# Attention schedule rework: unit 2's rotary add moved to VectorE, last units' transposes reordered, bias adds and down-weight loads shifted

A Trainium2 kernel in raw Bass, reviewed for correctness before it was run.

## The reference

~~~python
import numpy as np
import jax
import jax.numpy as jnp
def _softmax(x, axis=-1):
    return jax.nn.softmax(x, axis=axis)
def _gelu(x):
    return jax.nn.gelu(x, approximate=True)
def _silu(x):
    return jax.nn.silu(x)
def _sigmoid(x):
    return jax.nn.sigmoid(x)
def _layernorm(x, axis=-1, eps=1e-05):
    m = jnp.mean(x, axis=axis, keepdims=True)
    v = jnp.var(x, axis=axis, keepdims=True)
    return (x - m) / jnp.sqrt(v + eps)
def _scatter_add(tgt, idx, src, axis=0):
    return tgt.at[idx].add(src)
def _segment_sum(src, seg, n):
    return jax.ops.segment_sum(src, seg, n)
kernel_name = 'mk_seq_postln_d1_jaxref_r8_41ce86'
def setup_inputs(seed: int=0):
    np.random.seed(seed)
    _w = jnp.asarray
    def _L0_attn_setup():
        import jax, jax.numpy as jnp
        import numpy as np
        HEADS = 16
        DIM_HEAD = 64
        B, T, C = (4, 256, 128)
        def apply_rope(x):
            d = x.shape[-1]
            seq_len = x.shape[1]
            inv_freq = 1.0 / 10000.0 ** (jnp.arange(0, d, 2, dtype=jnp.float32) / d)
            pos = jnp.arange(seq_len, dtype=jnp.float32)
            ang = pos[:, None] * inv_freq[None, :]
            sin = jnp.sin(ang)[None]
            cos = jnp.cos(ang)[None]
            x1, x2 = (x[..., 0::2], x[..., 1::2])
            rot = jnp.stack([x1 * cos - x2 * sin, x1 * sin + x2 * cos], axis=-1)
            return rot.reshape(x.shape)
        key = jax.random.key(seed)
        ks = jax.random.split(key, 6)
        inner = HEADS * DIM_HEAD
        w = 0.02
        return {'x': jax.random.normal(ks[0], (B, T, C), dtype=jnp.float32), 'Wq': jax.random.normal(ks[1], (C, inner), dtype=jnp.float32) * w, 'Wk': jax.random.normal(ks[2], (C, inner), dtype=jnp.float32) * w, 'Wv': jax.random.normal(ks[3], (C, inner), dtype=jnp.float32) * w, 'Wo': jax.random.normal(ks[4], (inner, C), dtype=jnp.float32) * w, 'bo': jnp.zeros((C,), dtype=jnp.float32)}
    _L0_attn_in = _L0_attn_setup()
    def _L0_ffn_setup():
        import jax, jax.numpy as jnp
        import numpy as np
        B, S, H, E, K, I = (4, 256, 128, 8, 2, 512)
        GATE_EPS = 1e-06
        LN_EPS = 1e-05
        key = jax.random.key(seed)
        k0, k1, k2, k3 = jax.random.split(key, 4)
        x = jax.random.normal(k0, (B, S, H), jnp.float32)
        gate_w = jax.random.normal(k1, (E, H), jnp.float32) * np.float32(np.sqrt(2.0 / (H + E)))
        expert_bias = jnp.zeros((E,), jnp.float32)
        w_up = jax.random.normal(k2, (E, I, H), jnp.float32) * np.float32(np.sqrt(2.0 / (H + I)))
        w_down = jax.random.normal(k3, (E, H, I), jnp.float32) * np.float32(np.sqrt(2.0 / (H + I)))
        return {'x': x, 'gate_w': gate_w, 'expert_bias': expert_bias, 'w_up': w_up, 'w_down': w_down}
    _L0_ffn_in = _L0_ffn_setup()
    _d = {'L0_attn_x': _L0_attn_in['x'], 'L0_attn_Wq': _L0_attn_in['Wq'], 'L0_attn_Wk': _L0_attn_in['Wk'], 'L0_attn_Wv': _L0_attn_in['Wv'], 'L0_attn_Wo': _L0_attn_in['Wo'], 'L0_attn_bo': _L0_attn_in['bo'], 'L0_ffn_gate_w': _L0_ffn_in['gate_w'], 'L0_ffn_expert_bias': _L0_ffn_in['expert_bias'], 'L0_ffn_w_up': _L0_ffn_in['w_up'], 'L0_ffn_w_down': _L0_ffn_in['w_down']}
    _x0 = _d['L0_attn_x']
    _d['L0_attn_x'] = jax.random.normal(jax.random.fold_in(jax.random.key(seed), 1), (8, 512, 128), dtype=_x0.dtype)
    del _x0
    return _d
def reference(L0_attn_x, L0_attn_Wq, L0_attn_Wk, L0_attn_Wv, L0_attn_Wo, L0_attn_bo, L0_ffn_gate_w, L0_ffn_expert_bias, L0_ffn_w_up, L0_ffn_w_down):
    def _L0_attn_ref(x, Wq, Wk, Wv, Wo, bo):
        import jax, jax.numpy as jnp
        import numpy as np
        HEADS = 16
        DIM_HEAD = 64
        B, T, C = (4, 256, 128)
        def apply_rope(x):
            d = x.shape[-1]
            seq_len = x.shape[1]
            inv_freq = 1.0 / 10000.0 ** (jnp.arange(0, d, 2, dtype=jnp.float32) / d)
            pos = jnp.arange(seq_len, dtype=jnp.float32)
            ang = pos[:, None] * inv_freq[None, :]
            sin = jnp.sin(ang)[None]
            cos = jnp.cos(ang)[None]
            x1, x2 = (x[..., 0::2], x[..., 1::2])
            rot = jnp.stack([x1 * cos - x2 * sin, x1 * sin + x2 * cos], axis=-1)
            return rot.reshape(x.shape)
        b, t, c = x.shape
        h, d = (HEADS, DIM_HEAD)
        scale = d ** (-0.5)
        def split_heads(z):
            return z.reshape(b, t, h, d).transpose(0, 2, 1, 3).reshape(b * h, t, d)
        q = split_heads(x @ Wq)
        k = split_heads(x @ Wk)
        v = split_heads(x @ Wv)
        q = apply_rope(q)
        k = apply_rope(k)
        sim = jnp.einsum('bid,bjd->bij', q, k) * scale
        causal = jnp.tril(jnp.ones((t, t), dtype=bool))
        sim = jnp.where(causal[None], sim, -jnp.inf)
        attn = jax.nn.softmax(sim, axis=-1)
        out = jnp.einsum('bij,bjd->bid', attn, v)
        out = out.reshape(b, h, t, d).transpose(0, 2, 1, 3).reshape(b, t, h * d)
        return out @ Wo + bo
    def _L0_ffn_ref(x, gate_w, expert_bias, w_up, w_down):
        import jax, jax.numpy as jnp
        import numpy as np
        B, S, H, E, K, I = (4, 256, 128, 8, 2, 512)
        GATE_EPS = 1e-06
        LN_EPS = 1e-05
        logits = jnp.einsum('bsh,eh->bse', x, gate_w) + expert_bias
        weights = jax.nn.softmax(logits, axis=-1)
        top_w, top_i = jax.lax.top_k(weights, K)
        top_w = top_w / (jnp.sum(top_w, axis=-1, keepdims=True) + GATE_EPS)
        sparse_w = jnp.sum(jax.nn.one_hot(top_i, E, dtype=weights.dtype) * top_w[..., None], axis=-2)
        out = jnp.zeros_like(x)
        for e in range(E):
            h = jax.nn.gelu(jnp.einsum('bsh,ih->bsi', x, w_up[e]), approximate=False)
            y = jnp.einsum('bsi,hi->bsh', h, w_down[e])
            out = out + sparse_w[..., e:e + 1] * y
        mu = jnp.mean(out, axis=-1, keepdims=True)
        var = jnp.mean(jnp.square(out - mu), axis=-1, keepdims=True)
        out = (out - mu) * jax.lax.rsqrt(var + LN_EPS)
        return out + x
    x = L0_attn_x
    x = _layernorm(x + _L0_attn_ref(x, L0_attn_Wq, L0_attn_Wk, L0_attn_Wv, L0_attn_Wo, L0_attn_bo), axis=-1)
    x = _layernorm(x + _L0_ffn_ref(x, L0_ffn_gate_w, L0_ffn_expert_bias, L0_ffn_w_up, L0_ffn_w_down), axis=-1)
    return x
_drawn_inputs = setup_inputs
def setup_inputs(seed=0):
    import zlib
    import numpy as np
    out = dict(_drawn_inputs(seed))
    spreads = {'L0_attn_bo': (0.0, 0.1), 'L0_ffn_expert_bias': (0.0, 0.1)}
    factors = {'L0_attn_Wq': 8.0, 'L0_attn_Wk': 8.0}
    for name, (base, spread) in spreads.items():
        noise = np.random.default_rng([zlib.crc32(name.encode()), seed]).standard_normal(out[name].shape)
        drawn = base * np.exp(spread * noise) if base else spread * noise
        out[name] = jnp.asarray(drawn.astype(out[name].dtype))
    for name, factor in factors.items():
        out[name] = (out[name] * factor).astype(out[name].dtype)
    return out
~~~

## The kernel before

This version passed the check below.

Parts that the change does not touch are left out, as marked.

~~~python
import concourse.bass as bass
from concourse import mybir
from contextlib import ExitStack
from itertools import accumulate
F32 = mybir.dt.float32
F32R = mybir.dt.float32r
ALU = mybir.AluOpType
ACT = mybir.ActivationFunctionType
AX = mybir.AxisListType
P = 128
B, T, C = 8, 512, 128
D = 64
HEADS = 16
PAIRS = HEADS // 2
E, I = 8, 512
QB = T // P
NT = B * QB
IB = I // P
UNITS = B * PAIRS
BLK = 2 * QB
ORDER = [(0, 3), (1, 3), (0, 2), (1, 2), (0, 0), (1, 0), (0, 1), (1, 1)]
GROUPS = [[3], [2, 0], [1]]
FIRST_OF = [0, 2, 6]
DONE_BY = [2, 6, 8]
PLAIN = 2
SWAPPED = 2 * 16
SQ = 32
LANES = P // SQ
LOADED = LANES * 16
VS = 4
VBLOCKS = B * PAIRS // VS * QB
K = 2
def tiles_begun(batches):
    return (batches * T * K + E * (P - 1)) // P
TILES = tiles_begun(B)
TABLE = TILES + -TILES % 4
REGION = B * T + P
SPARE = E * REGION
Y0 = 2 * E * P
SPARES = SPARE + (E - 1) * P
XT, GROUP = 20, 4
HEAD, FRONT = B // 4, B // 2
KNOWN = B - 2
EARLY = (FRONT * T * K - E * (P - 1)) // P
EARLY -= EARLY % GROUP
PARTS = ((0, QB // 2), (QB // 2, QB))
CLASSES = B - FRONT + 1 + len(PARTS)
AB_SEGMENTS, LATE_SEGMENTS = 2 * E, CLASSES * E
COMPLETE = [EARLY + E] * HEAD + [tiles_begun(max(FRONT, b + 1)) for b in range(HEAD, B - 1)]
PART_COMPLETE = [TILES - (QB - end) * K for first, end in PARTS]
DIRECT = 3
FIRST_DIRECT, LAST_ROWS = TILES - DIRECT, (PARTS[-1][1] - PARTS[-1][0]) * P
LAST_ROW = Y0 + (B * T - LAST_ROWS) * K
assert FIRST_DIRECT >= PART_COMPLETE[-2]
BIG = 2.0 ** 20
ROW = C + 2
LN_EPS = 1e-5
SEED, LOGITS_READ, SHIFTED, CHOSEN, RANKS_READ, SLOTS, ROUTE = 5, 6, 8, 19, 24, 32, 32
HIGH_AT, SPLIT_AT = 1, 4
STATS_AT, NORM_AT, TURN_AT, LOGITS_AT, PICK_AT, CHOOSE_AT, RANK_AT, PLACE_AT = 1, 2, 3, 4, 5, 6, 7, 0
HEAD_AT, FRONT_AT = (HEAD + 1) * PAIRS, (FRONT + 1) * PAIRS
CLEARED_AT = FRONT * PAIRS
SUMS_AT, REST_AT, NEXT_AT = FRONT_AT + 5, FRONT_AT + PAIRS, FRONT_AT + PAIRS + 1
EARLY_AT, TABLE_AT = FRONT_AT + 6, FRONT_AT + PAIRS
BIAS_AT = 6
UP_AT = {58: (4,), 59: (5,), 60: (0, 1), 61: (2, 3), 62: (6, 7)}
POOL_SET = 11
MAGIC = 1.5 * 2.0 ** 23
STEPS_AT, STEPS_SET = 12, 4 + 2 * CLASSES + 1
COUNTED_HEAD, COUNTED_FRONT, COUNTED_EARLY, COUNTED_REST, COUNTED_NEXT = 8, 20, 31, 45, (52, 59)
I32 = mybir.dt.int32
BF16 = mybir.dt.bfloat16
LAST_TURN, LAST_LOGITS, LAST_EXP, LAST_RANK, LAST_TABLE, LAST_SENDS = 3, 4, 5, 7, 11, 7
LAST_COPY, LAST_PADS = 11, {21: (0, 1, 2, 3), 22: (4, 5), 23: (6, 7)}
LOAD_AT = {51: (0, 1), 58: (2, 3), 66: (4,)}
SUM_AT = {42: 0, 43: 1, 50: 2, 52: 3, 58: 4, 61: 5, 69: 6}
ADD_AT = {47: 0, 49: 1, 55: 2, 57: 3, 64: 4, 66: 5}
ROOTS_AT = {45: 0, 53: 1, 62: 2}
REFINE_AT = {46: 0, 54: 1, 63: 2}
FACTORS_AT = {54: (0, HEAD), 63: (HEAD, FRONT)}
MEET_AT, CLEAR_AT = 58, 20
NORM2_AT = {58 + i: (i // QB, i % QB, i % QB + 1) for i in range(HEAD * QB)}
NORM2_AT.update({67 + i: (HEAD, i, i + 1) for i in range(QB // 2)})
POOL_NORMS, LAST_NORMS = (0, 0, 0, 1, 1, 1, 0, 0), QB - PARTS[1][0]
AHEAD, XLEAD, W_LOADS = GROUP, 4, 18
EXPERTS_AT = {W_LOADS - AHEAD + 4 * i: (W_LOADS + 8 * i, min(W_LOADS + 8 * i + 8, TILES)) for i in range((TILES - W_LOADS + 7) // 8)}
EARLY_PLACES_AT = {50 + 2 * i: (4 * i, 4 * i + 4) for i in range(EARLY // 4)}
EARLY_NUMBERS_AT = {51 + 2 * i: (3 * i, 3 * i + 3) for i in range(W_LOADS // 3)}
SENDS = {1: (0,), 3: (1,), 4: (2, 3), 5: (4,), 6: (5,), 7: (6,)}
SENDS_LAST = {1: (0, 1), 3: (2,), 4: (3, 4, 5), 5: (6, 7)}
PLACES_AT = {t: (t, min(t + 8, TILES)) for t in range(EARLY, TILES, 8)}
SPACE = 448
WARM = 9
GATE_EPS = 1e-6
ROOT_SEED = float(0x5F3759DF)
NEWTON, STEPS = 3, 4
NEG = -3.0e38
HUGE = 3.0e38
def build_block(nc, xT_h, x_h, wqk_h, wv_h, wo_h, bo_h, cos_h, sin_h, gate_h, ebias_h, wup_h, wdown_h, xrows, yrows, turns, out_h):
    ctx = ExitStack()
    with ctx:
        def sb(name, shape, dtype=F32):
            return ctx.enter_context(nc.sbuf_tensor(name, shape, dtype))
        def in_turn(first, then):
            with ExitStack() as attention_only:
                held = [attention_only.enter_context(nc.sbuf_tensor(*of)) for of in first]
            return held, sb(*then)
        def ps(name, shape=(P, 512)):
            return ctx.enter_context(nc.psum_tensor(name, list(shape), F32))
        def sem(name):
            return ctx.enter_context(nc.semaphore(name))
# ... lines 112 to 135 left out
        qk = [sb(f"qk{i}", [P, 2, T]) for i in range(2)]
        qT, kT = ([qk[i][:, which, :] for i in range(2)] for which in range(2))
        shared = sb("shared", [P, 3 * QB * VS * P + PAIRS * P])
        V = [shared[:, i * QB * VS * P:(i + 1) * QB * VS * P].rearrange("p (b n) -> p b n", b=QB) for i in (1, 0)]
        wup = shared[:, QB * VS * P:QB * VS * P + E * I]
        wv = shared[:, 2 * QB * VS * P:2 * QB * VS * P + PAIRS * P]
        turning = shared[:, 2 * QB * VS * P + PAIRS * P:2 * QB * VS * P + PAIRS * P + 4 * T].rearrange("p (i t) -> p i t", t=T)
        q_cos, q_rot, k_rot, k_even = (turning[:, i, :] for i in range(4))
        qk_rot = turning[:, 1:3, :]
        PT = [sb(f"PT{i}", [P, T // SQ, 2 * QB, SQ]) for i in range(2)]
        OT = [sb(f"OT{i}", [P, T]) for i in range(2)]
        Sm_of = {3: sb("Sm3", [P, 2, T]), 2: sb("Sm2", [P, 2, 3 * P]), 0: sb("Sm0", [P, 2, P]), 1: sb("Sm1", [P, 2, 2 * P])}
        Sm = [Sm_of[qb][:, h, :] for h, qb in ORDER]
        (Pr_all, turned_pr, k_odd), f_acc = in_turn(
            [("Pr_all", [P, QB * (QB + 1) * P], F32), ("turned_pr", [P, LANES, 2 * QB, SQ], F32), ("k_odd", [P, T], F32)],
            ("f_acc", [P, NT, C], F32))
        k_cos = [k_even, k_odd[:, :]]
        ends = list(accumulate((qb + 1) * P for h, qb in ORDER))
        Pr = [Pr_all[:, end - (qb + 1) * P:end] for end, (h, qb) in zip(ends, ORDER)]
# ... lines 155 to 192 left out
        v_old, v_old_more = shared[:, 0:T], shared[:, T:2 * T]
        xt += [t[:, i * ROW:i * ROW + ROW] for t in (cos_t, sin_t, qT[1], v_old) for i in range(3)]
        xT = [sb(f"xT{i}", [P, P]) for i in range(4)]
        w_tile = [sb(f"w_tile{i}", [P, I]) for i in range(2)] + [qT[0], kT[0]]
        hT = [sb(f"hT{i}", [P, I]) for i in range(2)] + [x_next]
        w_stage = [w_tile[0], w_tile[1], hT[0], hT[1]]
        ys = [sb(f"ys{i}", [P, C])[:, :] for i in range(4)] + [t[:, i * C:i * C + C] for t in (OT[0], OT[1], kT[1], v_old_more) for i in range(4)]
        row_bits = sb("row_bits", [P, KNOWN * QB], I32)
        root_f = sb("root_f", [P, KNOWN * QB])
        st2 = sb("st2", [P, 2, NT, 6])
        mv2 = sb("mv2", [P, 2, NT, 2])
        ROOTS = [[(0, 0, HEAD)], [(0, HEAD, FRONT), (1, 0, HEAD)], [(0, FRONT, KNOWN), (1, HEAD, FRONT)],
# ... lines 205 to 209 left out
        def root_at(norm, batch):
            at = 0
            for part in ROOTS:
                for n, first, end in part:
                    if n == norm and first <= batch < end:
                        return at + QB * (batch - first)
                    at += QB * (end - first)
# ... lines 217 to 225 left out
        SB = [S_all[:, i, :] for i in range(4)]
        TB = ps("TB", (P, 2, 512))
        AO = ps("AO", (P, 2, 512))
        AB, OB = AO[:, 0, :], AO[:, 1, :]
# ... lines 230 to 248 left out
        XB, HB, FB = [AB[:, 0:P], TB[:, 1, 0:P]], SB[0:3], [OB[:, 0:C], TB[:, 0, 0:C]]
# ... lines 250 to 260 left out
        q_read, k_read = sem("q_read"), sem("k_read")
        k_kept, swapped = sem("k_kept"), sem("swapped")
        q_ready, k_ready, v_ready = sem("q_ready"), sem("k_ready"), sem("v_ready")
        scored = sem("scored")
        maxed = sem("maxed")
# ... lines 266 to 321 left out
        def wait(eng, semaphore, count):
            if not isinstance(count, int) or count > 0:
                eng.wait_ge(semaphore, count)
        def last_batch(batch):
            return batch == B - 1
        def attention_units(emit):
            for u in range(UNITS):
                emit(u, u % 2, u % PAIRS, u // PAIRS, u == 0, u == UNITS - 1)
        def tiles(eng, emit, late=None):
            for t in range(TILES):
                if t == EARLY and late is not None:
                    late()
                emit(t, t % XT, t == 0, t == TILES - 1)
# ... lines 335 to 342 left out
        ZERO = LATE_SEGMENTS
# ... lines 344 to 353 left out
        def _(sp):
            def attention_loads(u, p, n, batch, first, last):
                if first:
                    sp.dma_start(x_first[:, :], xT_h[:, 0:T]).then_inc(x0_in, 16)
                    sp.dma_start(cos_t[:, :], cos_h).then_inc(rope_in, 16)
                    sp.dma_start(w_stage[0][:, 2 * P:4 * P], wqk_h[:, 2 * P:4 * P]).then_inc(wqk_in[0], 16)
                    sp.dma_start(sin_t[:, :], sin_h).then_inc(rope_in, 16)
                    sp.dma_start(wv, wv_h).then_inc(wv_in, 16)
                    for i in range(1, PAIRS // 2):
                        sp.dma_start(w_stage[i][:, :], wqk_h[:, i * 4 * P:(i + 1) * 4 * P]).then_inc(wqk_in[i], 16)
                    for dst, src in ((bo_t, bo_h), (gate_t, gate_h), (ebias_t, ebias_h)):
                        sp.dma_start(dst[:, :], src).then_inc(consts_in, 16)
                if n == 0 and not last_batch(batch):
                    wait(sp, x_high, batch)
                    wait(sp, x_split, batch)
                    if batch == 1:
                        sp.wait_ge(v_proj, 3 * QB)
                    sp.dma_start(x_next[:, :], xT_h[:, bass.ds(batch * T + T, T)]).then_inc(x_next_in, 16)
                wait(sp, y_done, u - 1)
                sp.dma_start(wo[p][:, :], wo_h[bass.ds((u % PAIRS) * P, P), :]).then_inc(wo_in[p], 16)
                if first:
                    load_x(0)
                if n == 2 and not last_batch(batch):
                    load_x(batch + 1)
                if 1 <= u < 1 + E:
                    e = u - 1
                    sp.dma_start(wdown[:, e * IB:e * IB + IB, :], wdown_h[:, e * IB:e * IB + IB, :]).then_inc(w_in, 16)
                    sp.wait_ge(pad_set, 2)
                    sp.dma_start(xrows[SPARE + e * P:SPARE + e * P + P, :], pad_row(E + e)).then_inc(spare_sent, 16)
                if n == TURN_AT and batch > 0:
                    copy_rows(batch - 1)
                if u == CLEAR_AT:
                    for i in range(LAST_ROWS * K // P):
                        sp.dma_start(yrows[LAST_ROW + i * P:LAST_ROW + i * P + P, :], pad_rows[:, 0:C]).then_inc(cleared, 16)
                if u in EARLY_PLACES_AT:
                    sp.wait_ge(tables_ready, 1)
                    load_places(*EARLY_PLACES_AT[u])
                if u in EARLY_NUMBERS_AT:
                    of = EARLY_NUMBERS_AT[u]
                    experts.extend(values(mybir.EngineType.SP, tile_expert, of[0], of[1] - of[0], E - 1))
                if not last:
                    store_turned(u, p)
                if first:
                    load_turned(u, p)
                if u + 2 < UNITS:
                    swap(u + 2, p)
                if not first and not last:
                    load_turned(u, p)
                if u in UP_AT:
# ... lines 403 to 406 left out
                        sp.wait_ge(wv_split, 2)
                    if 6 in UP_AT[u]:
                        sp.wait_ge(q_ready, UNITS)
                    load_up(UP_AT[u][0])
                    sp.wait_ge(maxed, BLK * u + BLK)
                    for e in UP_AT[u][1:]:
                        load_up(e)
            rows, experts = [], []
            def store_turned(u, p):
                sp.wait_ge(turned, 2 * u + 2)
                wait(sp, turns_in, LOADED * (u - 1))
                sp.dma_start(turns[p * P:p * P + P, :], turned_pr[:, :, :, :].rearrange("p b c s -> p (b c s)")).then_inc(stored, 16)
            def load_turned(u, p):
                sp.wait_ge(stored, 16 * (u + 1))
                wait(sp, pv_done, u - 1)
                squares = turns[p * P:p * P + P, :].rearrange("(a r) (b n) -> b r a n", r=SQ, b=LANES)
                for b in range(LANES):
                    sp.dma_start(PT[p][SQ * b:SQ * b + SQ, LANES * (QB - 1):, :, :].rearrange("k a c s -> k a (c s)"),
                                 squares[b]).then_inc(turns_in, 16)
            def swap(u, p):
                sp.wait_ge(k_read, u + 1)
                sp.wait_ge(q_read, u + 1)
                wait(sp, scored, BLK * (u - 1))
                sp.dma_start(qk[p][0:P:2, :, :], qk_rot[1:P:2, :, :]).then_inc(swapped, 16)
                sp.dma_start(qk[p][1:P:2, :, :], qk_rot[0:P:2, :, :]).then_inc(swapped, 16)
            def load_places(first, end):
                rows.extend(values(mybir.EngineType.SP, tile_row, first, end - first, SPARES))
            def load_x(b):
                rows = x_h.rearrange("(t p) c -> p t c", p=P)
                sp.dma_start(x_acc[:, b * QB:b * QB + QB, :], rows[:, b * QB:b * QB + QB, :]).then_inc(x_in, 16)
            def load_up(e):
                sp.dma_start(wup[:, e * I:e * I + I], wup_h[:, e * I:e * I + I]).then_inc(w_in, 16)
            def copy_rows(b):
                sp.wait_ge(x1_ready, (QB + 1) * (b + 1))
                sp.dma_start(pay[b % 2][:, :, 1, 0:C], pay[b % 2][:, :, 0, 0:C]).then_inc(pay_copied, 16)
                sp.dma_start(x_acc[:, b * QB:b * QB + QB, :], pay[b % 2][:, :, 0, 0:C]).then_inc(x1_kept, 16)
            attention_units(attention_loads)
            for i in range(2):
                sp.wait_ge(rows_sent[i], 16 * QB * K * KNOWN // 2)
            sp.wait_ge(spare_sent, 16 * E)
            sp.wait_ge(tables_ready, 1)
            def load_y(b):
                for t in range(COMPLETE[b] - XT, COMPLETE[b]):
                    sp.wait_ge(ys_sent[t % XT], 16 * (t // XT + 1))
                y_v = yrows[Y0:Y0 + B * T * K, :].rearrange("(t p k) c -> p t (k c)", p=P, k=K)
# ... lines 452 to 468 left out
            def load_rows(t, s):
                if t == 8:
                    sp.wait_ge(scored, BLK * UNITS)
                    sp.wait_ge(k_ready, UNITS)
                    sp.wait_ge(q_read, UNITS)
                if t == XT - 3:
# ... lines 475 to 521 left out
        def _(pool):
# ... lines 523 to 543 left out
            def rotate_q(u, p):
                pool.wait_ge(swapped, SWAPPED * (2 * u + 1 if u < PLAIN else u + PLAIN + 1))
                nc.gpsimd.tensor_tensor(qT[p][:, :], q_cos, qT[p][:, :], ALU.add).then_inc(q_ready, 1)
            def turn_k(u):
                pool.wait_ge(k_kept, u - PLAIN + 1)
                nc.gpsimd.tensor_tensor(k_rot, k_cos[u % 2], sin_t[:, :], ALU.mult)
                nc.gpsimd.tensor_tensor(k_cos[u % 2], k_cos[u % 2], cos_t[:, :], ALU.mult).then_inc(k_read, 1)
            def rotate_k(u, p):
                pool.wait_ge(swapped, SWAPPED * (u + PLAIN + 1))
                nc.gpsimd.tensor_tensor(kT[p][:, :], k_cos[p], kT[p][:, :], ALU.add).then_inc(k_ready, 1)
            def split_weights(i):
                pool.wait_ge(wqk_in[i], 16)
# ... lines 556 to 574 left out
            def norm_half(b, half):
                for i in range(QB // 2 * half, QB // 2 * half + QB // 2):
                    norm_tile(b, i)
                if half == 1:
                    name_rows(b)
            def add_bias(b):
                pool.wait_ge(x_in, 16 * (b + 1))
                part = x_acc[:, b * QB:b * QB + QB, :]
# ... lines 583 to 651 left out
                done(nc.gpsimd.tensor_scalar(rows, tiles_[:, :], float(P), None, ALU.mult))
                done(nc.gpsimd.tensor_tensor(rows, rows, region_late[:, :], ALU.add))
            def rest_front():
                done(nc.gpsimd.tensor_scalar(left[:, :], starts_ab[:, E:2 * E + 1], float(-EARLY), 0.0, ALU.add, ALU.max))
                done(nc.gpsimd.tensor_tensor(used[:, :], left[:, 1:E + 1], left[:, 0:E], ALU.subtract))
                done(nc.gpsimd.tensor_tensor(used[:, :], full[:, :], used[:, :], ALU.subtract))
                done(nc.gpsimd.tensor_tensor(later[:, :], used[:, :], begun[0][:, :], ALU.subtract))
                done(nc.gpsimd.tensor_scalar(later[:, :], later[:, :], 0.0, 0.0, ALU.add, ALU.max))
                done(nc.gpsimd.tensor_tensor(later[:, :], later[:, :], begun[0][:, :], ALU.add))
                done(nc.gpsimd.tensor_tensor(lengths(0), later[:, :], used[:, :], ALU.subtract))
                done(nc.gpsimd.tensor_tensor(lengths(1), begun[1][:, :], later[:, :], ALU.subtract))
                first_rows(0, used)
                first_rows(1, later)
                first_rows(2, begun[1])
            def count_next(i):
                pool.wait_ge(routed, ROUTE * (FRONT + i - 1))
                whole(begun[i], 1.0)
                done(nc.gpsimd.tensor_tensor(lengths(i), begun[i][:, :], begun[i - 1][:, :], ALU.subtract))
                first_rows(i + 1, begun[i])
            def attention(u, p, n, batch, first, last):
                if u == STEPS_AT:
                    set_steps()
                if u == CLEARED_AT:
                    clear_sums()
                if u == HEAD_AT + 1:
                    count_head()
                if u == FRONT_AT + 1:
                    count_front()
                if u == SUMS_AT:
                    sum_front()
                if u == REST_AT:
                    pool.wait_ge(steps_set, STEPS_SET)
                    rest_front()
                if u == NEXT_AT:
                    count_next(2)
                if u == NEXT_AT + PAIRS:
                    count_next(3)
                if batch > 1 and n == PLACE_AT + 1:
                    rows_ready(batch - 2)
                if batch > 1:
                    for choice in (SENDS_LAST if last_batch(batch) else SENDS).get(n, ()):
                        send_row(batch - 2, choice)
                if batch > 0 and n == NORM_AT:
                    refine_x1(batch - 1)
                if batch > 0 and n == NORM_AT + 1:
                    norm_half(batch - 1, 1)
                if n == SPLIT_AT and not last_batch(batch):
                    split_x(batch, u)
                if PLAIN <= u + 1 < UNITS:
                    rotate_q(u + 1, 1 - p)
                    rotate_k(u + 1, 1 - p)
                if u + 2 < UNITS:
                    turn_k(u + 2)
                if batch > 0 and n == NORM_AT:
                    norm_half(batch - 1, 0)
                if u == 1:
                    pool.wait_ge(consts_in, 16 * 3)
                    add_bias(0)
                if n == BIAS_AT and not last_batch(batch):
                    add_bias(batch + 1)
                if 1 < batch < B - 1 and n == PAIRS - 1:
                    send_row(batch - 2, n)
                if 1 <= u < 1 + PAIRS // 2:
                    pool.wait_ge(q_ready, u + 2)
                    split_weights(u - 1)
                if 2 + PAIRS // 2 <= u < 4 + PAIRS // 2:
                    split_values(u - 2 - PAIRS // 2)
            rotate_q(0, 0)
            rotate_q(1, 1)
            rotate_k(1, 1)
            attention_units(attention)
            pool.wait_ge(cleared, 16 * (LAST_ROWS * K // P))
            rows_ready(B - 2)
            u = UNITS - 1
            for choice, (step, count) in enumerate((
                    (maxed, BLK * u), (maxed, BLK * UNITS), (exped, BLK * UNITS), (pt_ready, 2 * UNITS), (pv_done, UNITS),
                    (y_done, UNITS), (y_read, 2 * UNITS), (xT_ready, 2))):
                pool.wait_ge(step, count)
                send_row(B - 2, choice)
            nc.gpsimd.iota(token_id, pattern=[[1, LAST_ROWS]], base=LAST_ROW // K, channel_multiplier=0,
                           allow_small_or_imprecise_dtypes=True).then_inc(tokens_set, 1)
            def send_y(t, s, first, last):
# ... lines 734 to 761 left out
        def _(pe):
            def project(bank, n, which, batch):
                at = (n % 2) * 2 * P + which * P
                if isinstance(batch, int) and batch == 0:
                    return nc.tensor.matmul(bank[:, :], w_stage[n // 2][:, at:at + P], x_first[:, :], start=True, stop=True)
                high, low = (wqk[:, n // 2, i, at:at + P] for i in range(2))
# ... lines 768 to 770 left out
            def inputs_ready(n, batch):
                if isinstance(batch, int) and batch == 0:
                    pe.wait_ge(w0_in if n == 0 else wqk_in[n // 2], 16)
                    pe.wait_ge(x0_in, 16)
# ... lines 775 to 821 left out
            def score(u, p, group):
                for i, qb in enumerate(GROUPS[group]):
                    at = 3 * P * i
                    for h in range(2):
                        half = slice(D * h, D * h + D)
                        nc.tensor.matmul(SB[2 * (group % 2) + h][:, at:at + (qb + 1) * P], qT[p][half, qb * P:qb * P + P],
                                         kT[p][half, 0:(qb + 1) * P], start=True, stop=True).then_inc(scored, 1)
            def transpose(u, p, group):
                pe.wait_ge(exped, BLK * u + DONE_BY[group])
                if u == UNITS - 1 and group > 0:
                    pe.wait_ge(maxed, BLK * UNITS)
                elif group == 2:
# ... lines 834 to 848 left out
            def attend(u, p):
                pe.wait_ge(v_ready, QB * (u // VS + 1))
                pe.wait_ge(turns_in, LOADED * (u + 1))
                if u < UNITS - 1:
                    pe.wait_ge(k_kept, min(u + 2, UNITS - PLAIN))
                    if u + 3 >= UNITS:
                        pe.wait_ge(y_read, 2 * (u - 1) + 1)
# ... lines 856 to 913 left out
            def attention(u, p, n, batch, first, last):
# ... lines 915 to 923 left out
                        project_v(block, v_bank(block))
                    pe.wait_ge(pool_set, POOL_SET)
                second = ((n + 2) % PAIRS, batch + 1 if n >= PAIRS - 2 else batch)
                pe.wait_ge(q_ready, u + 1)
                pe.wait_ge(k_ready, u + 1)
                wait(pe, maxed, BLK * u)
                score(u, p, 0)
                if u >= 2:
                    project_out(u - 2, p)
                elif first:
                    pe.wait_ge(q_read, 2)
                    project_v(QB - 1, v_bank(QB - 1))
                    pe.wait_ge(k_read, 1)
                    pe.wait_ge(v_ready, 1)
                if batch > 0 and n == TURN_AT + 1:
                    pe.wait_ge(x1T_ready, batch)
                if batch > 0 and n == LOGITS_AT + 1:
                    pe.wait_ge(routed, ROUTE * (batch - 1) + LOGITS_READ)
                if batch > 1 and n == 0:
                    pe.wait_ge(routed, ROUTE * (batch - 2) + RANKS_READ)
                if u == TABLE_AT + 1:
                    pe.wait_ge(tables_ready, 1)
                score(u, p, 1)
                pe.wait_ge(maxed, BLK * u + DONE_BY[0])
                score(u, p, 2)
                if not first:
                    transpose(u - 1, 1 - p, 1)
                if u + 2 < UNITS:
                    project_k(u + 2, *second)
                if 1 <= u <= VBLOCKS - QB:
                    project_v(QB + u - 1)
                if not first:
                    transpose(u - 1, 1 - p, 2)
                if u + 2 < UNITS:
                    project_q(u + 2, *second)
                if batch > 0 and n == TURN_AT:
                    transpose_x1(batch - 1, u)
                if batch > 0 and n == LOGITS_AT:
                    logits(batch - 1, u)
                if batch > 0 and n == RANK_AT:
                    rank(batch - 1, u)
                if u == TABLE_AT:
                    turn_places(0, batch - 1, u)
                if not first:
                    attend(u - 1, 1 - p)
            def turn_places(n, b, u):
                pe.wait_ge(places_ready, n + 1)
                bank_free(b, u)
# ... lines 972 to 1022 left out
            def ffn(t, s, first, last):
# ... lines 1024 to 1030 left out
                if t == 1:
                    pe.wait_ge(w_in, 16 * 2 * E)
                    pe.wait_ge(y_read, 2 * UNITS - 2)
                if not first:
                    down(t - 1, e)
                route_last(t)
# ... lines 1037 to 1061 left out
        def _(act):
# ... lines 1063 to 1069 left out
            def exp(u, p, j):
# ... lines 1071 to 1080 left out
                nc.scalar.activation(Pr[j][:, 0:n], Sm[j], ACT.Exp, bias=nmax[:, j:j + 1], scale=-1.0,
                                     accum_out=rsum[p][:, h * QB + qb:h * QB + qb + 1]).then_inc(exped, 1)
            def copy_pt(u, p, group):
                act.wait_ge(transposed, 2 * u + group + (1 if u == UNITS - 1 else 0))
                if group == 1:
# ... lines 1086 to 1092 left out
            def keep_k(u):
                act.wait_ge(k_proj, u + 1)
                act.wait_ge(k_ready, u - 1)
                nc.scalar.activation(k_cos[u % 2], k_bank(u), ACT.Copy).then_inc(k_kept, 1)
            def copy_x1T(b):
                act.wait_ge(x1_tr, b + 1)
                nc.scalar.activation(x1T[:, :], route_bank(b), ACT.Copy).then_inc(x1T_ready, 1)
            def copy_o(u, p):
                act.wait_ge(pv_done, u + 1)
                wait(act, y_done, u - 1)
                nc.scalar.activation(OT[p][:, :], o_bank(u), ACT.Copy).then_inc(o_ready, 1)
            def exp_logits(b):
                act.wait_ge(routed, ROUTE * b + SHIFTED)
                nc.scalar.activation(wt[:, :, :], lg[:, :, :], ACT.Exp).then_inc(gate_exp, 1)
            def attention(u, p, n, batch, first, last):
                if first:
                    for block in range(QB):
                        copy_v(block, v_bank(block))
                if u >= 2:
                    copy_o(u - 2, p)
                if not first:
                    for j in range(FIRST_OF[2], BLK):
                        exp(u - 1, 1 - p, j)
                if n == HIGH_AT and not last_batch(batch):
                    act.wait_ge(x_next_in, 16 * (batch + 1))
                    wait(act, q_proj, PAIRS * batch)
                    nc.scalar.activation(x_hi[(batch + 1) % 2][:, :], x_next[:, :], ACT.Copy).then_inc(x_high, 1)
                if batch > 0 and n == PICK_AT:
                    exp_logits(batch - 1)
                exp(u, p, 0)
                exp(u, p, 1)
                if not first:
                    copy_pt(u - 1, 1 - p, 1)
                if u + 2 < UNITS:
                    keep_k(u + 2)
                if 1 <= u <= VBLOCKS - QB:
                    copy_v(QB + u - 1)
                if not first:
                    copy_pt(u - 1, 1 - p, 2)
                if batch > 0 and n == TURN_AT:
                    copy_x1T(batch - 1)
                for j in range(FIRST_OF[1], FIRST_OF[2]):
                    exp(u, p, j)
            attention_units(attention)
            def copy_xT(t):
                act.wait_ge(x_tr, t + 1)
                nc.scalar.activation(xT[t % 4][:, :], XB[t % 2], ACT.Copy).then_inc(xT_ready, 1)
            def gelu(t):
                act.wait_ge(up_done, t + 1)
                nc.scalar.activation(hT[t % 3][:, :], HB[t % 3][:, :], ACT.Gelu).then_inc(gelu_done, 1)
            u = UNITS - 1
            for j in range(FIRST_OF[2], BLK):
                exp(u, 1, j)
            copy_pt(u, 1, 1)
            copy_pt(u, 1, 2)
            copy_xT(0)
            nc.scalar.activation(warm[:, :], eps_t[:, :], ACT.Gelu)
# ... lines 1150 to 1153 left out
            def ffn(t, s, first, last):
                if t == LAST_EXP + 1:
                    copy_xT(t + 3)
                if t + 1 < TILES:
                    gelu(t + 1)
                if t + 3 < TILES and t != LAST_EXP + 1:
                    copy_xT(t + 3)
                if not first and t - 1 < FIRST_DIRECT:
                    weight_y(t - 1)
                if t == TILES - 2:
# ... lines 1164 to 1223 left out
        def _(dve):
            steps = [0]
            def done(ins):
                steps[0] += 1
                ins.then_inc(chain, 1)
                dve.wait_ge(chain, steps[0])
            swap = [i ^ 1 for i in range(32)]
            def rope_q(u):
                dve.wait_ge(q_proj, u + 1)
                wait(dve, q_ready, u)
                bank = q_bank(u)
                nc.vector.tensor_tensor(q_cos, bank[:, :], cos_t[:, :], ALU.mult)
                nc.vector.tensor_tensor(q_rot, bank[:, :], sin_t[:, :], ALU.mult).then_inc(q_read, 1)
                if u < PLAIN:
                    dve.wait_ge(q_read, u + 1)
                    nc.vector.stream_shuffle(qT[u % 2], q_rot, swap).then_inc(swapped, SWAPPED)
            def second_k():
                dve.wait_ge(k_proj, 2)
                bank = k_bank(1)
                nc.vector.tensor_tensor(k_cos[1], bank[:, :], cos_t[:, :], ALU.mult)
                nc.vector.tensor_tensor(k_rot, bank[:, :], sin_t[:, :], ALU.mult).then_inc(k_read, 1)
                dve.wait_ge(k_read, 2)
                nc.vector.stream_shuffle(kT[1], k_rot, swap).then_inc(swapped, SWAPPED)
            def turn(u, h):
                dve.wait_ge(exped, BLK * u + h + 1)
                wait(dve, stored, 16 * u)
                nc.vector.transpose(turned_pr[:, :, h:2 * QB:2, :].rearrange("p b k s -> p k b s"),
                                    Pr[h].rearrange("p (k b s) -> p k b s", b=LANES, s=SQ)).then_inc(turned, 1)
            def first_k():
                dve.wait_ge(k_proj, 1)
                nc.vector.tensor_tensor(k_cos[0], SB[2][:, :], cos_t[:, :], ALU.mult)
                nc.vector.tensor_tensor(k_rot, SB[2][:, :], sin_t[:, :], ALU.mult).then_inc(k_read, 1)
                dve.wait_ge(k_read, 1)
                nc.vector.stream_shuffle(kT[0], k_rot, swap).then_inc(swapped, SWAPPED)
                dve.wait_ge(swapped, 2 * SWAPPED)
                nc.vector.tensor_tensor(kT[0][:, :], k_cos[0], kT[0][:, :], ALU.add).then_inc(k_ready, 1)
            def mask_max(u, j):
                h, qb = ORDER[j]
                group = [qb in members for members in GROUPS].index(True)
                n, at = (qb + 1) * P, 3 * P * GROUPS[group].index(qb)
                dve.wait_ge(scored, BLK * u + (DONE_BY[group] if len(GROUPS[group]) > 1 else j + 1))
                wait(dve, exped, BLK * (u - 1) + j + 1)
                nc.vector.tensor_tensor_reduce(out=Sm[j], in0=SB[2 * (group % 2) + h][:, at:at + n], in1=causal[:, T - n:T],
                                               scale=-0.125, scalar=HUGE, op0=ALU.add, op1=ALU.min,
                                               accum_out=nmax[:, j:j + 1]).then_inc(maxed, 1)
            def invert(u, p):
# ... lines 1270 to 1450 left out
            def attention(u, p, n, batch, first, last):
# ... lines 1452 to 1456 left out
                    rope_q(1)
                    for dst, eps in ((eps_t, LN_EPS), (eps_sum, 4 * LN_EPS), (eps_half, LN_EPS / 4)):
                        nc.vector.memset(dst[:, :], eps)
                    dve.wait_ge(pool_set, POOL_SET)
                mask_max(u, 0)
                mask_max(u, 1)
                if u == 0:
                    second_k()
                if u == 1:
                    rope_q(2)
                if u >= 2:
                    scale_y(u - 2)
                for j in range(FIRST_OF[1], FIRST_OF[2]):
                    mask_max(u, j)
                if not first and not last:
                    for h in range(2):
                        turn(u, h)
                for j in range(FIRST_OF[2], BLK):
                    mask_max(u, j)
                if first:
                    for h in range(2):
                        turn(u, h)
                if not first and u + 2 < UNITS:
                    rope_q(u + 2)
                if batch > 1 and n == PLACE_AT:
                    place_rows(batch - 2)
                if batch > 0:
                    if n == STATS_AT:
                        normalize(batch - 1)
                        seed_root(batch - 1)
                    if n == LOGITS_AT:
                        dve.wait_ge(consts_in, 16 * 3)
                        read_logits(batch - 1)
                        shift_logits(batch - 1)
                    if n == PICK_AT:
                        mark_first(batch - 1)
                        drop_first(batch - 1)
                    if n == CHOOSE_AT:
                        mark_second(batch - 1)
                        choose(batch - 1)
                    if n == RANK_AT:
                        read_ranks(batch - 1)
                if u == EARLY_AT:
                    early_places()
                if u == TABLE_AT:
                    write_tables(0, route_bank(batch - 1), slice(0, EARLY))
                if last:
                    place_rows(batch - 1)
                if not first:
                    invert(u - 1, 1 - p)
            def copy_last():
# ... lines 1508 to 1709 left out
def rope_tables():
# ... lines 1711 to 1714 left out
    cos = np.tile(np.repeat(np.cos(ang), 2, axis=0), (2, 1))
    sin = np.tile((np.sin(ang)[:, None, :] * sign[::-1]).reshape(D, T), (2, 1))
    return np.ascontiguousarray(cos, np.float32), np.ascontiguousarray(sin, np.float32)
def kernel(**inputs):
# ... lines 1719 to 1741 left out
    args = [nc.dram_tensor(k, v.shape, mybir.dt.from_np(v.dtype), kind="ExternalInput").ap() for k, v in arrays.items()]
    args.append(nc.dram_tensor("xrows", (SPARES + P, ROW), F32, kind="Internal").ap())
    args.append(nc.dram_tensor("yrows", (Y0 + B * T * K, C), F32, kind="Internal").ap())
    args.append(nc.dram_tensor("turns", (2 * P, 2 * T), F32, kind="Internal").ap())
    out = nc.dram_tensor("out_0", (B * T, C), F32, kind="ExternalOutput").ap()
# ... lines 1747 to 1750 left out
~~~

## The change

The change evens out engine load at the two ends of the attention phase. The rotary sums of unit 2 move from GpSimd to VectorE through `rotate_both`, with a matching wait in `swap`, so that GpSimd is not the bottleneck while the pipeline fills. In the last two units, which project nothing further, the group 1 transposes and their copies run ahead of the next scores. The bias add for a batch moves to that batch's first unit, and the down-weight loads and spare-row stores move out of the opening units into later ones.

~~~diff
--- before.py
+++ after.py
@@ -61,9 +61,10 @@
 HEAD_AT, FRONT_AT = (HEAD + 1) * PAIRS, (FRONT + 1) * PAIRS
 CLEARED_AT = FRONT * PAIRS
 SUMS_AT, REST_AT, NEXT_AT = FRONT_AT + 5, FRONT_AT + PAIRS, FRONT_AT + PAIRS + 1
 EARLY_AT, TABLE_AT = FRONT_AT + 6, FRONT_AT + PAIRS
-BIAS_AT = 6
+BIAS_AT = 0
+LONE = UNITS - 2
 UP_AT = {58: (4,), 59: (5,), 60: (0, 1), 61: (2, 3), 62: (6, 7)}
 POOL_SET = 11
 MAGIC = 1.5 * 2.0 ** 23
 STEPS_AT, STEPS_SET = 12, 4 + 2 * CLASSES + 1
@@ -85,8 +86,9 @@
 AHEAD, XLEAD, W_LOADS = GROUP, 4, 18
 EXPERTS_AT = {W_LOADS - AHEAD + 4 * i: (W_LOADS + 8 * i, min(W_LOADS + 8 * i + 8, TILES)) for i in range((TILES - W_LOADS + 7) // 8)}
 EARLY_PLACES_AT = {50 + 2 * i: (4 * i, 4 * i + 4) for i in range(EARLY // 4)}
 EARLY_NUMBERS_AT = {51 + 2 * i: (3 * i, 3 * i + 3) for i in range(W_LOADS // 3)}
+DOWN_AT = {u: e for e, u in enumerate((13, 14, 15, 21, 22, 23, 29, 30))}
 SENDS = {1: (0,), 3: (1,), 4: (2, 3), 5: (4,), 6: (5,), 7: (6,)}
 SENDS_LAST = {1: (0, 1), 3: (2,), 4: (3, 4, 5), 5: (6, 7)}
 PLACES_AT = {t: (t, min(t + 8, TILES)) for t in range(EARLY, TILES, 8)}
 SPACE = 448
@@ -374,10 +376,10 @@
                 if first:
                     load_x(0)
                 if n == 2 and not last_batch(batch):
                     load_x(batch + 1)
-                if 1 <= u < 1 + E:
-                    e = u - 1
+                if u in DOWN_AT:
+                    e = DOWN_AT[u]
                     sp.dma_start(wdown[:, e * IB:e * IB + IB, :], wdown_h[:, e * IB:e * IB + IB, :]).then_inc(w_in, 16)
                     sp.wait_ge(pad_set, 2)
                     sp.dma_start(xrows[SPARE + e * P:SPARE + e * P + P, :], pad_row(E + e)).then_inc(spare_sent, 16)
                 if n == TURN_AT and batch > 0:
@@ -425,8 +427,10 @@
                                  squares[b]).then_inc(turns_in, 16)
             def swap(u, p):
                 sp.wait_ge(k_read, u + 1)
                 sp.wait_ge(q_read, u + 1)
+                if u == PLAIN + 1:
+                    sp.wait_ge(q_ready, u)
                 wait(sp, scored, BLK * (u - 1))
                 sp.dma_start(qk[p][0:P:2, :, :], qk_rot[1:P:2, :, :]).then_inc(swapped, 16)
                 sp.dma_start(qk[p][1:P:2, :, :], qk_rot[0:P:2, :, :]).then_inc(swapped, 16)
             def load_places(first, end):
@@ -670,8 +674,10 @@
                 first_rows(i + 1, begun[i])
             def attention(u, p, n, batch, first, last):
                 if u == STEPS_AT:
                     set_steps()
+                if n == BIAS_AT and batch > 0:
+                    add_bias(batch)
                 if u == CLEARED_AT:
                     clear_sums()
                 if u == HEAD_AT + 1:
                     count_head()
@@ -696,9 +702,9 @@
                 if batch > 0 and n == NORM_AT + 1:
                     norm_half(batch - 1, 1)
                 if n == SPLIT_AT and not last_batch(batch):
                     split_x(batch, u)
-                if PLAIN <= u + 1 < UNITS:
+                if PLAIN < u + 1 < UNITS:
                     rotate_q(u + 1, 1 - p)
                     rotate_k(u + 1, 1 - p)
                 if u + 2 < UNITS:
                     turn_k(u + 2)
@@ -706,10 +712,8 @@
                     norm_half(batch - 1, 0)
                 if u == 1:
                     pool.wait_ge(consts_in, 16 * 3)
                     add_bias(0)
-                if n == BIAS_AT and not last_batch(batch):
-                    add_bias(batch + 1)
                 if 1 < batch < B - 1 and n == PAIRS - 1:
                     send_row(batch - 2, n)
                 if 1 <= u < 1 + PAIRS // 2:
                     pool.wait_ge(q_ready, u + 2)
@@ -942,12 +946,14 @@
                 if batch > 1 and n == 0:
                     pe.wait_ge(routed, ROUTE * (batch - 2) + RANKS_READ)
                 if u == TABLE_AT + 1:
                     pe.wait_ge(tables_ready, 1)
+                if u >= LONE:
+                    transpose(u - 1, 1 - p, 1)
                 score(u, p, 1)
                 pe.wait_ge(maxed, BLK * u + DONE_BY[0])
                 score(u, p, 2)
-                if not first:
+                if 0 < u < LONE:
                     transpose(u - 1, 1 - p, 1)
                 if u + 2 < UNITS:
                     project_k(u + 2, *second)
                 if 1 <= u <= VBLOCKS - QB:
@@ -1118,11 +1124,13 @@
                     wait(act, q_proj, PAIRS * batch)
                     nc.scalar.activation(x_hi[(batch + 1) % 2][:, :], x_next[:, :], ACT.Copy).then_inc(x_high, 1)
                 if batch > 0 and n == PICK_AT:
                     exp_logits(batch - 1)
+                if u >= LONE:
+                    copy_pt(u - 1, 1 - p, 1)
                 exp(u, p, 0)
                 exp(u, p, 1)
-                if not first:
+                if 0 < u < LONE:
                     copy_pt(u - 1, 1 - p, 1)
                 if u + 2 < UNITS:
                     keep_k(u + 2)
                 if 1 <= u <= VBLOCKS - QB:
@@ -1243,8 +1251,12 @@
                 nc.vector.tensor_tensor(k_cos[1], bank[:, :], cos_t[:, :], ALU.mult)
                 nc.vector.tensor_tensor(k_rot, bank[:, :], sin_t[:, :], ALU.mult).then_inc(k_read, 1)
                 dve.wait_ge(k_read, 2)
                 nc.vector.stream_shuffle(kT[1], k_rot, swap).then_inc(swapped, SWAPPED)
+            def rotate_both(u, p):
+                dve.wait_ge(swapped, SWAPPED * (u + PLAIN + 1))
+                nc.vector.tensor_tensor(kT[p][:, :], k_cos[p], kT[p][:, :], ALU.add).then_inc(k_ready, 1)
+                nc.vector.tensor_tensor(qT[p][:, :], q_cos[:, :], qT[p][:, :], ALU.add).then_inc(q_ready, 1)
             def turn(u, h):
                 dve.wait_ge(exped, BLK * u + h + 1)
                 wait(dve, stored, 16 * u)
                 nc.vector.transpose(turned_pr[:, :, h:2 * QB:2, :].rearrange("p b k s -> p k b s"),
@@ -1475,8 +1487,10 @@
                     mask_max(u, j)
                 if first:
                     for h in range(2):
                         turn(u, h)
+                if u + 1 == PLAIN:
+                    rotate_both(PLAIN, PLAIN % 2)
                 if not first and u + 2 < UNITS:
                     rope_q(u + 2)
                 if batch > 1 and n == PLACE_AT:
                     place_rows(batch - 2)
~~~

## The check

The check is the build for the chip, then a run in the instruction-level simulator with its race detector on. The run must end, and the outputs must be finite and agree with the reference within bounds. The ways it can end:

A. it passes
B. a data race: two accesses to the same memory (SBUF, PSUM or DRAM) that nothing orders, a PSUM bank conflict among them
C. a semaphore race: a wait that different increments can meet, or an increment or clear that is not ordered with a wait and can change what the wait sees
D. deadlock or hang: instructions wait on each other for ever, whether the build finds the cycle, the simulator stops, or the run times out
E. NaN or inf turns up in an output or on the way
F. wrong values: finite, but they differ from the reference by more than the check allows
G. a read of memory that was never written or still holds another tile's data, or an access out of bounds
H. the build refuses the kernel: no space, an operand or instruction that the hardware rules do not allow, or a check of the builder such as low-precision accumulation
I. the chip stops the program with an error

## The review, before the run

**Rotary hand-over, units 2 and 3 (least trusted).**
- `k_rot` is a single buffer, `turning[:, 2, :]`. GpSimd's `turn_k(u)` writes it, and the two DMAs of `swap(u)` read it through `qk_rot`.
- `turn_k(u)` has one wait of its own: `pool.wait_ge(k_kept, u - PLAIN + 1)`. That covers `k_cos[u % 2]` but says nothing about `k_rot`.
- The write-after-read on `k_rot` was closed by program order. `rotate_q(u + 1)` and `rotate_k(u + 1)` ran just before `turn_k(u + 2)`, and their `swapped` wait proved that `swap(u + 1)` had finished reading.

In numbers, the four shuffles bring `swapped` to 128, `swap(2)` to 160 and `swap(3)` to 192.
- Before the change, GpSimd in unit 1 waited for 160 and then ran `turn_k(3)`.
- Now `PLAIN < u + 1` is `2 < 2`, so the rotation is skipped and `turn_k(3)` waits only for `k_kept` 2.
- The later `pool.wait_ge(q_ready, u + 2)`, which is 3, would prove the reads done. It stands after `turn_k(3)`.

Indirect ordering, traced backwards from `k_kept` 2:
- ACT's `keep_k(3)` waits for `k_proj` 4 and `k_ready` 2. The latter comes from `first_k` and `rotate_k(1)`.
- `project_k(3)` on TensorE follows waits for `q_ready` 2, `k_ready` 2 and `maxed` 10. DVE reaches `maxed` 10 before it even runs `rope_q(2)`.
- `swap(2)` cannot issue until `rope_q(2)` raises `q_read` to 3.
- The first engine wait on `swapped` 160 is in DVE's `rotate_both`, and nothing in this visible chain waits for `rotate_both`.

The GpSimd write `nc.gpsimd.tensor_tensor(k_rot, k_cos[u % 2], sin_t[:, :], ALU.mult)` for unit 3 is therefore unordered with the `swap(2)` reads. They can also overlap in time, since SP first works through `store_turned(0)` and `load_turned(0)`. The new `sp.wait_ge(q_ready, u)` delays only `swap(3)`. It protects the `swapped` count, not `k_rot`. `q_rot` is safe because `rope_q(3)` follows `rotate_both` on DVE and waits for `q_ready` 3.

**Rest of `rotate_both`.**
- The wait value 32 * 5 = 160 is right.
- `k_cos[0]` reaches DVE through `k_read` 3, `swap(2)` and then `swapped`. `keep_k(4)` waits for `k_ready` 3, so that buffer is safe.
- `q_ready` now has two producers, as `k_ready` already had. GpSimd's `rotate_q(3)` needs 192, which needs `q_ready` 3 from DVE, so increments cannot swap places.
- No cycle: `swap(2)` needs `turn(0)`, `turn_k(2)` and `rope_q(2)`, all issued before `rotate_both`.
- From `swap(4)` on, `k_read` again implies the preceding GpSimd rotation.

**Bias.** For b > 0, `add_bias(b)` runs at unit 8b. The matching `scale_y` runs at DVE unit 8b + 2. For b > 0, SP issues `load_x(b + 1)` at 8b + 2, after `swap(8b + 3)` waited for `turn_k(8b + 3)`, which follows the bias add. The `x_in` threshold is not confused there.

**Down weights and spare rows.** There are still eight loads, so `w_in` reaches 16 * 2 * E. The first `pad_set` wait is at 13, ahead of the `pad_rows` reads at `CLEAR_AT` 20. The last spare store is at 30, and SP waits for `spare_sent` after attention. A hidden GpSimd wait on `spare_sent` before unit 30 would hang, but none is visible.

**Last units.** `LONE` is 62, where projections have ended. `transpose(u - 1, 1 - p, 1)` needs `exped` 8(u - 1) + 6, reached at the end of ACT unit u - 1, after the older `copy_pt` calls. Moving `copy_pt` ahead of `exp(u, p, 0)` waits on a transpose that TensorE issues without needing unit u's exponentials. The order of `transposed` increments is unchanged.

**Shapes and numerics.** `rotate_both` has the same operands and fp32 add as before, all starting at partition 0.

Chances: A 8%, B 81%, C 2%, D 4%, E 1%, F 3%, G 0.5%, H 0.5%, I 0%.

Forecast: B.

## The result

The version failed with a data race.

~~~text
RaceCondition: Single-core race (core 0)
WRITE(shared) without proper synchronization with prior op READ(shared) that updates swapped to 144, but this WRITE only waited on swapped >= 128. The prior op is SDMA packets on HWDGE queue of SP (qSPDynamicHW) engines 0,1,2,3,4,5,6,7,8,9,10,11,12,13,14,15 (#19 on engine 0).
Prior Instruction I-76 :  SP DMACopy wait:S[scored]>=8 out=[dt.float32@qk0_set:[[2048, 64], [1, 1024]]] in=[dt.float32@shared_set+12800:[[14336, 64], [1, 1024]]] queue=qSPDynamicHW mode=Copy oob_is_err=True cce_op=AluOpType.bypass single_packet=False ant_dge_precooked=False  update:S[swapped]+=16
Current Instruction I-2919 :  PL TensorTensor wait:S[k_kept]>=2 out=[dt.float32@shared_set+6144:[[7168, 128], [1, 512]]] in=[dt.float32@k_odd_set:[[512, 128], [1, 512]], dt.float32@sin_t_set:[[512, 128], [1, 512]]] op=AluOpType.mult 
~~~

## The repair

A later version passed the same check. Against the failing version:

~~~diff
--- before.py
+++ after.py
@@ -544,18 +544,20 @@
             nc.gpsimd.affine_select(out=ident[:, :], in_=ident[:, :], compare_op=ALU.not_equal, fill=1.0,
                                     base=0, pattern=[[-1, P]], channel_multiplier=1).then_inc(pool_set, 1)
             nc.gpsimd.affine_select(out=causal[:, T - P:T], in_=causal[:, T - P:T], compare_op=ALU.is_ge, fill=NEG,
                                     base=0, pattern=[[-1, P]], channel_multiplier=1).then_inc(pool_set, 1)
             def rotate_q(u, p):
                 pool.wait_ge(swapped, SWAPPED * (2 * u + 1 if u < PLAIN else u + PLAIN + 1))
                 nc.gpsimd.tensor_tensor(qT[p][:, :], q_cos, qT[p][:, :], ALU.add).then_inc(q_ready, 1)
             def turn_k(u):
                 pool.wait_ge(k_kept, u - PLAIN + 1)
+                if u == PLAIN + 1:
+                    pool.wait_ge(q_ready, u)
                 nc.gpsimd.tensor_tensor(k_rot, k_cos[u % 2], sin_t[:, :], ALU.mult)
                 nc.gpsimd.tensor_tensor(k_cos[u % 2], k_cos[u % 2], cos_t[:, :], ALU.mult).then_inc(k_read, 1)
             def rotate_k(u, p):
                 pool.wait_ge(swapped, SWAPPED * (u + PLAIN + 1))
                 nc.gpsimd.tensor_tensor(kT[p][:, :], k_cos[p], kT[p][:, :], ALU.add).then_inc(k_ready, 1)
             def split_weights(i):
                 pool.wait_ge(wqk_in[i], 16)
                 if i == 0:
                     pool.wait_ge(w0_in, 16)
@@ -1249,19 +1251,19 @@
                 dve.wait_ge(k_proj, 2)
                 bank = k_bank(1)
                 nc.vector.tensor_tensor(k_cos[1], bank[:, :], cos_t[:, :], ALU.mult)
                 nc.vector.tensor_tensor(k_rot, bank[:, :], sin_t[:, :], ALU.mult).then_inc(k_read, 1)
                 dve.wait_ge(k_read, 2)
                 nc.vector.stream_shuffle(kT[1], k_rot, swap).then_inc(swapped, SWAPPED)
             def rotate_both(u, p):
                 dve.wait_ge(swapped, SWAPPED * (u + PLAIN + 1))
                 nc.vector.tensor_tensor(kT[p][:, :], k_cos[p], kT[p][:, :], ALU.add).then_inc(k_ready, 1)
-                nc.vector.tensor_tensor(qT[p][:, :], q_cos[:, :], qT[p][:, :], ALU.add).then_inc(q_ready, 1)
+                nc.vector.tensor_tensor(qT[p][:, :], q_cos, qT[p][:, :], ALU.add).then_inc(q_ready, 1)
             def turn(u, h):
                 dve.wait_ge(exped, BLK * u + h + 1)
                 wait(dve, stored, 16 * u)
                 nc.vector.transpose(turned_pr[:, :, h:2 * QB:2, :].rearrange("p b k s -> p k b s"),
                                     Pr[h].rearrange("p (k b s) -> p k b s", b=LANES, s=SQ)).then_inc(turned, 1)
             def first_k():
                 dve.wait_ge(k_proj, 1)
                 nc.vector.tensor_tensor(k_cos[0], SB[2][:, :], cos_t[:, :], ALU.mult)
                 nc.vector.tensor_tensor(k_rot, SB[2][:, :], sin_t[:, :], ALU.mult).then_inc(k_read, 1)
~~~

## Which parts matter

Each of these was run through the same check:

- only the part of the repair at lines 553 to 553 (from `nc.gpsimd.tensor_tensor(k_rot, k_cos[u % 2], sin_t[:, :], ALU.mult)`) of the failing version: passed the check
- only the part of the repair at lines 1258 to 1258 (from `nc.vector.tensor_tensor(qT[p][:, :], q_cos[:, :], qT[p][:, :], ALU.add`) of the failing version: failed with a data race, as before

## Why

**The fault.** `k_rot` is one buffer, `turning[:, 2, :]` inside `shared`. GpSimd's `turn_k(u)` writes it, and the two DMAs of `swap(u)` read it through `qk_rot`. `turn_k` has a single wait of its own, `pool.wait_ge(k_kept, u - PLAIN + 1)`, which says nothing about those reads.

In the passing version the order came from the instructions in front. In GpSimd's unit 1, the guard `if PLAIN <= u + 1 < UNITS:` ran `rotate_q(2)` and `rotate_k(2)` before `turn_k(3)`. Both waited for `swapped` 32 * (2 + 2 + 1) = 160. The change made the guard `if PLAIN < u + 1 < UNITS:` and moved that work to VectorE's `rotate_both`. The wait left GpSimd with it.

**Reading the message.**
- I-2919 waits `S[k_kept]>=2`, so u - 2 + 1 = 2 and u = 3. It reads `k_odd_set`, which is `k_cos[1]`. It writes `shared_set+6144`: `turning` starts at 2 * 4 * 4 * 128 + 8 * 128 = 5120, so 6144 is slice 2, `k_rot`. This is the first instruction of `turn_k(3)`.
- I-76 waits `S[scored]>=8`, so 8 * (u - 1) = 8 and u = 2. It writes `qk0_set`. It reads 1024 elements from 12800 = 7168 + 5632, which is partition 1 from `q_rot` onward, through elements 5632 to 6655. That includes all of `k_rot` on the odd partitions. This is the first DMA of `swap(2)`.
- The four shuffles, 32 each, bring `swapped` to 128. This DMA brings it to 144 and the second to 160. The last `swapped` wait on GpSimd before the write is that of `rotate_k(1, 1)`, 32 * 4 = 128. That is the message's 128 against 144.

No other route orders the two. By the printed waits, TensorE's `project_k(3)` stands behind `maxed` 8 + 2 = 10. VectorE reaches that count before `rope_q(2)`, whose `q_read` increment `swap(2)` needs. GpSimd's own `pool.wait_ge(q_ready, u + 2)`, value 3, comes after `turn_k(3)`.

**The repair.** The two lines that matter are in `turn_k`: `if u == PLAIN + 1:` with `pool.wait_ge(q_ready, u)`. For u = 3 GpSimd now waits for `q_ready` 3. The first two increments are `rotate_q(0)` and `rotate_q(1)`. GpSimd's next one, `rotate_q(3)`, comes later in its own program, so the third is from `rotate_both`. `rotate_both` issues only after `swapped` 160, so both reads have finished.

This is a real ordering and not a silenced check. `swap(3)` cannot help to fill that 160, because SP holds it until `q_ready` 3. One unit is enough: `turn_k(2)` is covered by the 128, and from `turn_k(4)` on, `rotate_k(u - 1)` stands in front again, with 192 for `swap(3)`.

The change from `q_cos[:, :]` to `q_cos` names the same access and has nothing to do with the fault. The runs decide this: the `turn_k` part alone passed, and the `q_cos` part alone failed with a data race, as before.

**Not settled.** The tool stopped at the first DMA. The second reads `k_rot` on the even partitions and lacked the same order, but no run reports it. Nothing shows how often the write would land before or during the reads, or what values would result. The rest of the change (bias adds, down-weight loads, reordered transposes) stayed in and passed with the repair.

## On a chip

By the code it could do harm: if GpSimd overwrites `k_rot` while or before `swap(2)` reads it, part of unit 2's `kT[0]` is built from unit 3's products, giving finite wrong values without an error. The Trainium skill's "Trainium Architecture — The Big Picture" calls unsynchronised concurrent access to the same memory a real hazard; whether the timing on a chip would hit it is not run.

## The review in hindsight

The review was right, on the cause as well as the letter. The deciding step was to ask what used to order the reuse of `k_rot`, and to find that it was the `swapped` wait of other instructions: "The write-after-read on `k_rot` was closed by program order." It then put numbers on the new guard, "`PLAIN < u + 1` is `2 < 2`, so the rotation is skipped", and named the pair that the tool reported, `turn_k(3)` against the reads of `swap(2)`.

It also tried to close the suspicion through the indirect path, `k_kept` back to `project_k(3)` and `maxed` 10, and found that nothing in this visible chain waits for `rotate_both`. It noticed that `pool.wait_ge(q_ready, u + 2)` would have proved the order but stands too late; the repair puts a wait for that same count, 3, in front of the write. It read the new wait in `swap` correctly as a guard for the count and not for `k_rot`.

Its indirect tracing covered only the printed waits in front of `project_k`, whose body is left out, and said so with "visible chain"; the tool's message confirms that no hidden wait closed the gap.

## What to carry to other kernels

When an instruction moves from one engine to another, its waits move too. List every later access on the old engine that relied on those waits by program order, and check that a wait in front of each one still orders it. At the boundary trip of a changed loop guard, compare the highest count the engine has waited for, itself or through another engine that waited for it, with the count that the last reader raises: here 128 against 160. A wait that would prove the order but stands after the write does not help.
